# A change to a kernel

A Trainium2 kernel in raw Bass. Each change is traced through the code before it is run; then its result is given, and at the end why.

## The inputs

The reference program's inputs, by name, type and shape:

~~~text
x: float32 [8, 256, 256]
ctx_2048: float32 [8, 77, 512]
mask_BxS2_ik0: int32 [8, 77]
mask_BxS2_if0: int32 [8, 77]
L0_xattn_b: float32 [1]
L0_ffn_gate_w: float32 [256, 8]
L0_ffn_Wg: float32 [8, 256, 704]
L0_ffn_Wu: float32 [8, 256, 704]
L0_ffn_Wd: float32 [8, 704, 256]
L0_ffn_Sg: float32 [256, 352]
L0_ffn_Su: float32 [256, 352]
L0_ffn_Sd: float32 [352, 256]
L1_xattn_W_in: float32 [256, 256]
L1_xattn_b_in: float32 [256]
L1_xattn_g_res: float32 [256]
L1_xattn_g_init: float32 [512]
L1_ffn_gate_w: float32 [32, 256]
L1_ffn_e_bias: float32 [32]
L1_ffn_up_w: float32 [32, 128, 256]
L1_ffn_down_w: float32 [32, 256, 128]
L1_ffn_shared_up_w: float32 [512, 256]
L1_ffn_shared_down_w: float32 [256, 512]
~~~

## The kernel

This version passes the check below. Parts that the changes do not touch are left out, as marked.

~~~python
from contextlib import ExitStack
import numpy as np
import concourse.bass as bass
from concourse import mybir
F32 = mybir.dt.float32
BF16 = mybir.dt.bfloat16
I32 = mybir.dt.int32
U32 = mybir.dt.uint32
ALU = mybir.AluOpType
ACT = mybir.ActivationFunctionType
AX = mybir.AxisListType
P = 128
B, S, D = 8, 256, 256
NT = B * S // P
NG = NT // 4
KV = 77
NH, DH = 8, 32
E0, I0, IS0 = 8, 704, 352
E1 = 32
NBLK = NT * 2 + E0 - 1
WE = 4 * I0 + 6 * D
WSH = 4 * IS0 + 3 * D
SC = 4
TOPK = 6
RW = 300
# ... lines 26 to 28 left out
TRASH = P * P + P
LOW = -3.0e38
EARLY = 12
LATE = NT - EARLY
EPS = 1e-5
RSQ_MAGIC = 1597463007.0
CI = 0
CL = CI + P
CT = CL + 77
CT2 = CT + 77
CIO = CT2 + 512
CTC = CIO + NBLK
CJ = CTC + 2
CTR = CJ + 1
CIM = CTR + P
CLO = CIM + 16
CT6 = CLO + 64
CT0 = CT6 + NT
NC_ = CT0 + NT
# ... lines 48 to 72 left out
class Queue:
    def __init__(self, sem):
        self.sem, self.count, self.items, self.met = sem, 0, [], {}
    def __call__(self, fn, *after, sig=True):
        for w in after:
            if w is None:
                continue
            sem, value = w
            if self.met.get(sem.name, 0) < value:
                self.met[sem.name] = value
                self.items.append((None, sem, value))
        self.items.append((fn, self.sem if sig else None, 1))
        if sig:
            self.count += 1
        return (self.sem, self.count)
    def wait(self, w):
        sem, value = w
        if self.met.get(sem.name, 0) < value:
            self.met[sem.name] = value
            self.items.append((None, sem, value))
    def dma(self, fn, sem, value, *after):
        self(fn, *after, sig=False)
        self.items[-1] = (fn, sem, 16)
        return (sem, value)
    def begin(self):
        self.parts, self.common = [], self.items
        self.at = self.count, dict(self.met)
    def part(self):
        self.count, self.met, self.items = self.at[0], dict(self.at[1]), []
    def keep(self, limit):
        self.parts.append((limit, self.items))
    def run(self, eng, items):
        for fn, sem, value in items:
            if fn is None:
                eng.wait_ge(sem, value)
            else:
                ins = fn(eng)
                if sem is not None:
                    ins.then_inc(sem, value)
    def choose(self, eng, n, parts):
        limit, items = parts[0]
        if len(parts) == 1:
            self.run(eng, items)
            return
        with eng.If(n <= limit):
            self.run(eng, items)
        with eng.Else():
            self.choose(eng, n, parts[1:])
    def issue(self, eng):
        self.run(eng, self.common)
        self.choose(eng, self.n, self.parts)
def build(nc, x, ctxt, mask, plT, b0, gate0, w0, w0s, winT, b_in, g_res, g_init, gate1, e_bias, w1, consts, out):
    xd = x.rearrange("b (s p) d -> p (b s) d", p=P)
    od = out.rearrange("b (s p) d -> p (b s) d", p=P)
    DX = nc.dram_tensor("sorted_x", (NBLK * P, RW0), F32).ap()
    DY = nc.dram_tensor("sorted_y", (TRASH0 + B * S * 2, D), F32).ap()
    DS = nc.dram_tensor("patches", (2, KV + 1, B * D), F32).ap()
    DX1 = nc.dram_tensor("rows_in", (P * P + 1, RW), F32).ap()
    DY1 = nc.dram_tensor("rows_out", (TRASH + B * S * TOPK, D), F32).ap()
    with ExitStack() as st:
        def alloc(st, name, shape, dt=F32):
            return st.enter_context(nc.sbuf_tensor(name, shape, dt))
        def sb(name, shape, dt=F32):
            return alloc(st, name, shape, dt)
        def sem(name):
            return st.enter_context(nc.semaphore(name))
        pe, act, dve, pool, sp = (Queue(sem("s_" + n)) for n in ("pe", "act", "dve", "pool", "sp"))
        X = sb("X", [P, NT, D])
        CC = sb("CC", [P, NC_])
        IDB = sb("IDB", [P, P], BF16)
        TRB = sb("TRB", [P, P], BF16)
        ONB = sb("ONB", [P, P], BF16)
        EB = sb("EB", [P, 32])
# ... lines 146 to 148 left out
        GR = sb("GR", [P, 2])
        BNS = sb("BNS", [P, 4, 6])
        MV = sb("MV", [P, NT, 2])
        VE = sb("VE", [P, NT])
        RS = sb("RS", [P, NT])
        RT = sb("RT", [P, NT])
        RI = sb("RI", [P, NT], I32)
        RI2 = sb("RI2", [P, NT], I32)
        R2 = sb("R2", [P, NT])
        XT = sb("XT", [P, 2, 2, P])
        XTR = sb("XTR", [P, 2, 2, P])
        M8 = sb("M8", [P, 8])
        RD = sb("RD", [P, 8])
        PR = sb("PR", [P, 4, NT])
        SLOT = sb("SLOT", [P, 2, NT], U32)
        TAB = sb("TAB", [1, NBLK], I32)
        PB = st.enter_context(nc.psum_tensor("PB", [P, 8, 512], F32))
        s_x = [sem(f"s_x{i}") for i in range(NG)]
        s_in = {n: sem("s_in_" + n) for n in ("cc", "b0", "ctx0", "ctx1", "mask", "pl", "sm", "gi", "bin", "win", "ws", "w5", "w4", "dp")}
        s_w = [sem(f"s_w{i}") for i in range(4)]
        s_w1 = [sem(f"s_w1{i}") for i in range(5)]
        s_row = [sem(f"s_row{i}") for i in range(NG)]
        s_pad = sem("s_pad")
        s_xb = [sem(f"s_xb{i}") for i in range(6)]
        s_yb = [sem(f"s_yb{i}") for i in range(16)]
        s_y6 = [sem(f"s_y6{i}") for i in range(9)]
        s_xs = [sem(f"s_xs{i}") for i in range(3)]
        s_zero, s_spill, s_out = (sem(n) for n in ("s_zero", "s_spill", "s_out"))
        s_sc = [sem(f"s_sc{i}") for i in range(NG)]
        s_ga = [sem(f"s_ga{i}") for i in range(4)]
        ident = CC[:, CI:CI + P]
        one = ExitStack()
        WS = sb("WS", [P, WSH])
        WK = sb("WK", [P, 5152])
        BIG = alloc(one, "BIG", [P, E0, WE])
        ROOM = BIG[:, 5:8, :].rearrange("p e c -> p (e c)")
        CX = ROOM[0:KV, 0:4096].rearrange("k (b d) -> k b d", b=B)
        A = ROOM[:, 4096:8320]
        DPA = ROOM[0:KV + 1, 8320:10368].rearrange("k (b d) -> k b d", b=B)
        SELA = ROOM[0:KV + 1, 10368:12416]
        MB = ROOM[:, 12416:13032]
        SS = WK[:, 0:2 * NH * KV].rearrange("p (a h k) -> p a h k", a=2, h=NH)
        PT = WK[0:KV, 1232:2256]
        OT = WK[:, 2256:2512].rearrange("p (h d) -> p h d", h=NH)
        KB = WK[:, 2512:3744].rearrange("p (b c h k) -> p b c h k", b=2, c=2, h=4)
        VA = WK[0:KV, 3744:4272].rearrange("k (b h d) -> k b h d", b=2, h=NH)
        XN = WK[:, 4272:4784].rearrange("p (a d) -> p a d", a=2)
        MI = WK[:, 0:B * KV].bitcast(I32)
        XNA = BIG[:, 4, 0:NT * RW0].rearrange("p (t d) -> p t d", t=NT)
        PLT = WK[0:KV, 4784:4792]
        PLI = WK[0:KV, 4792:4800].bitcast(I32)
        GI = WK[0:KV, 4800:5056]
        def load(name, k, dst, src, q=sp, *after):
            return q.dma(lambda e: e.dma_start(dst, src), s_in[name], 16 * k, *after)
# ... lines 203 to 219 left out
        t_w = [sp.dma(lambda e, j=j: e.dma_start(BIG[:, j, :], w0[j]), s_w[j], 16) for j in range(4)]
        def whole(steps):
            while True:
                try:
                    next(steps)
                except StopIteration as end:
                    return end.value
        def rsqrt_steps(v, y, *after):
# ... lines 228 to 232 left out
            for k in range(3):
                y0 = ri2.bitcast(F32) if k == 0 else y
                yield 0
                t = dve(lambda e, y0=y0: e.scalar_tensor_tensor(rt, y0, -0.5, y0, ALU.mult, ALU.mult), t)
# ... lines 237 to 241 left out
        def rsqrt(v, y, *after):
            return whole(rsqrt_steps(v, y, *after))
        t_idb = dve(lambda e: e.tensor_copy(IDB[:], ident), t_cc)
        t_trb = dve(lambda e: e.tensor_copy(TRB[:], CC[:, CTR:CTR + P]), t_cc)
# ... lines 246 to 252 left out
        def stats(tile, *after):
            k = len(bn) % 4
            t = dve(lambda e: e.bn_stats(BNS[:, k, :], X[:, tile, :]), *after, bn[-4] if len(bn) > 3 else None)
            bn.append(dve(lambda e: e.bn_aggr(MV[:, tile, :], BNS[:, k, :]), t))
            return bn[-1]
        T_RS = {}
        behind = []
        def tick(n=1):
            for _ in range(n):
                if behind and next(behind[0], 2) == 2:
                    behind.pop(0)
        def finish():
            while behind:
                tick()
        def norm_steps(g, t, to, scale):
            a, b = 4 * g, 4 * g + 4
            t = dve(lambda e: e.tensor_scalar(VE[:, a:b], MV[:, a:b, 1], EPS, None, ALU.add), t)
            yield 0
            t = yield from rsqrt_steps(VE[:, a:b], RS[:, a:b], t)
            if scale is not None:
                yield 0
                t = dve(lambda e: e.tensor_scalar(R2[:, a:b], RS[:, a:b], scale, None, ALU.mult), t)
            to[g] = t
        def first_norm(g):
            for i in range(4 * g, 4 * g + 4):
                dve(lambda e, i=i: e.bn_stats(BNS[:, i % 4, :], X[:, i, :]), t_x[g], *bn[-4:])
            for i in range(4 * g, 4 * g + 4):
                t = dve(lambda e, i=i: e.bn_aggr(MV[:, i, :], BNS[:, i % 4, :]), (dve.sem, dve.count - 3))
                bn.append(t)
            behind.append(norm_steps(g, t, T_RS, float(DH) ** -0.5))
        PLB = A[0:KV, 256:256 + B * P].rearrange("k (b p) -> k b p", b=B)
        ROW = A[:, 1280:1280 + B * KV].rearrange("p (u k) -> p u k", u=2)
        HIT = A[:, 1900:1900 + B * KV].rearrange("p (u k) -> p u k", u=2)
        MK = A[:, 2520:2536].rearrange("p (k b) -> p k b", k=2)
        MKB = A[:, 2540:2540 + 16 * KV].rearrange("p (k b j) -> p k b j", k=2, b=B)
        CS = A[0:KV, 3780:3780 + 6 * B].rearrange("k (b s) -> k b s", b=B)
        CM = A[0:KV, 3830:3830 + 2 * B].rearrange("k (b s) -> k b s", b=B)
        CV = A[0:KV, 3850:3858]
        CR = A[0:KV, 3860:3868]
        F = {}
        def job_row(u):
            if u == 0:
                t = dve(lambda e: e.tensor_copy(PLT, PLI), t_pl)
                F["plb"] = dve(lambda e: e.tensor_copy(PLB, PLT.unsqueeze(2).broadcast_to([KV, B, P])), t, t_z)
            for b in range(4):
                t = pe(lambda e, b=b: e.matmul(PB[:, 7, b * KV:(b + 1) * KV], PLB[:, 4 * u + b, :],
                                               CC[0:KV, CT:CT + KV], start=True, stop=True), F["plb"], t_cc,
                       F.get("b7"))
            F["b7"] = dve(lambda e: e.tensor_scalar(ROW[:, u, :], PB[:, 7, 0:4 * KV], -1.0, None, ALU.add), t)
        def job_neg():
            t = dve(lambda e: e.tensor_scalar(HIT, ROW, 0.0, float(S), ALU.is_lt, ALU.mult), F["b7"])
            F["row"] = dve(lambda e: e.tensor_tensor(ROW, ROW, HIT, ALU.add), t)
        def job_mark(k):
            t = dve(lambda e: e.tensor_scalar(HIT, ROW, CC[:, CTC + k:CTC + k + 1], None, ALU.is_equal), F["row"])
            t = dve(lambda e: e.tensor_reduce(MK[:, k, :], HIT.rearrange("p u (b k) -> p (u b) k", k=KV), AX.X,
                                              ALU.max), t)
            F["mk"] = dve(lambda e: e.tensor_copy(MKB[:, k, :, :], MK[:, k, :].unsqueeze(2).broadcast_to([P, B, KV])), t)
            if k == 1:
                F["one"] = dve(lambda e: e.memset(SELA, 1.0))
        def job_cnt(q):
            for b in (2 * q, 2 * q + 1):
                for k in range(2):
                    t = pe(lambda e, b=b, k=k: e.matmul(
                        PB[0:KV, 7, (b % 2) * S:(b % 2 + 1) * S], MKB[:, k, b, :],
                        CC[:, CT2 + k * S:CT2 + (k + 1) * S], start=(k == 0), stop=(k == 1)), F["mk"], F["b7"])
            s = SELA[0:KV, q * 512:(q + 1) * 512]
            F["b7"] = dve(lambda e: e.tensor_scalar(s, PB[0:KV, 7, :], -1.0, 0.0, ALU.add, ALU.max), t, F["one"])
            F["sel"] = dve(lambda e: e.tensor_scalar(s, s, float(KV - 1), CC[0:KV, CJ:CJ + 1],
                                                     ALU.min, ALU.is_equal), F["b7"])
        def job_cstat(q):
            for b in (2 * q, 2 * q + 1):
                t = dve(lambda e, b=b: e.bn_stats(CS[:, b, :], CX[:, b, :]), *t_cx)
            for b in (2 * q, 2 * q + 1):
                t = dve(lambda e, b=b: e.bn_aggr(CM[:, b, :], CS[:, b, :]), t)
            F["cm"] = t
        def job_crs():
            t = dve(lambda e: e.tensor_tensor(CV, CM[:, :, 0], CM[:, :, 0], ALU.mult), F["cm"])
            t = dve(lambda e: e.tensor_tensor(CV, CV, CM[:, :, 1], ALU.add), t)
            t = dve(lambda e: e.tensor_scalar(CV, CV, EPS, None, ALU.add), t)
            F["cr"] = rsqrt(CV, CR, t)
        HP = A[0:KV, 256:256 + 1024].rearrange("k (q b d) -> k q b d", q=2, b=2)
        def job_hp(q):
            for b in range(2):
                F["hp"] = dve(lambda e, b=b: e.scalar_tensor_tensor(
                    HP[:, q % 2, b, :], CX[:, 2 * q + b, 0:D], CR[:, 2 * q + b:2 * q + b + 1], GI,
                    ALU.mult, ALU.mult), F["cr"], t_gi, F["mk"], F.get(("dp", q - 2)))
        def job_dp(q):
            F[("dp", q)] = pe(lambda e: e.matmul(PB[0:KV, 7, :], CC[0:KV, CL:CL + KV],
                                                 HP[:, q % 2, :, :].rearrange("k b d -> k (b d)"),
                                                 start=True, stop=True), F["hp"], F["b7"])
            F["b7"] = act(lambda e: e.activation(DPA[0:KV, 2 * q:2 * q + 2, :].rearrange("k b d -> k (b d)"),
                                                 PB[0:KV, 7, :], ACT.Copy), F[("dp", q)])
# ... lines 345 to 349 left out
        TK = [{} for _ in range(NT)]
        def tk(i, what):
            return TK[i].get(what) if 0 <= i < NT else None
        def att_keys(b):
            for c in range(2):
                t = pe(lambda e, c=c: e.transpose(PB[:, 0, c * 80:c * 80 + KV], CX[:, b, c * P:(c + 1) * P],
                                                  CC[0:KV, CI:CI + KV]), t_cx[b > 1], t_cc, tk(2 * b - 1, "kb"), F.get(("n2", 0)))
            for j in range(4):
                t2 = act(lambda e, j=j: e.activation(
                    KB[32 * j:32 * j + 32, b % 2, :, j, :],
                    PB[32 * j:32 * j + 32, 0, 0:160].rearrange("p (c k) -> p c k", c=2)[:, :, 0:KV], ACT.Copy),
                    t, t_kb0, tk(2 * b - 3, "L"))
            for i in (2 * b, 2 * b + 1):
                TK[i]["kb"] = F["kb"] = t2
        def att_values(b):
            t3 = pool(lambda e: e.tensor_scalar(
                VA[:, b % 2, :, 0:DH], CX[:, b, D:2 * D].rearrange("k (h d) -> k h d", h=NH), 1.0, 0.0,
                ALU.mult, ALU.add), t_va0, t_cx[b > 1], tk(2 * b - 3, "pv"))
            for i in (2 * b, 2 * b + 1):
                TK[i]["va"] = t3
        def att0(i):
            g = TK[i]
            g["xn"] = dve(lambda e: e.tensor_scalar(XN[:, i % 2, :], X[:, i, :], MV[:, i, 0:1], R2[:, i:i + 1],
                                                    ALU.subtract, ALU.mult), T_RS[i // 4], tk(i - 2, "tq"))
        def att1(i):
            g = TK[i]
            for c in range(2):
                g["tq"] = pe(lambda e, c=c: e.transpose(PB[:, 1, c * P:(c + 1) * P], XN[:, i % 2, c * P:(c + 1) * P],
                                                        ident), g["xn"], tk(i - 1, "xt"), F.get(("n2", 1)))
            g["xt"] = F["xt"] = act(lambda e: e.activation(XT[:, i % 2, :, :].rearrange("p c t -> p (c t)"), PB[:, 1, 0:D],
                                                 ACT.Copy), g["tq"], tk(i - 2, "L"))
            if i % 2 == 0:
                att_keys(i // 2)
# ... lines 383 to 400 left out
        def att2x(i):
            s = SS[:, i % 2, :, :]
            TK[i]["ex"] = act(lambda e: e.activation(s, s, ACT.Exp), TK[i]["s2"])
        def att3(i):
            g = TK[i]
            for h in range(NH):
                g["tp"] = pe(lambda e, h=h: e.transpose(PB[0:KV, 4 + h // 4, (h % 4) * P:(h % 4 + 1) * P],
                                                        SS[:, i % 2, h, :], ident), g["ex"], tk(i - 1, "pt"))
            g["pt"] = act(lambda e: e.activation(PT, PB[0:KV, 4:6, :].rearrange("p u c -> p (u c)"), ACT.Copy),
                          g["tp"], tk(i - 1, "pv"))
# ... lines 411 to 426 left out
        def att5(i):
            TK[i]["st"] = stats(i, TK[i]["o2"])
            tick()
        T_R2 = {}
        N2 = [{} for _ in range(NT)]
        def n2(i, what):
            return N2[i].get(what) if 0 <= i < NT else None
        def router1(i):
            N2[i]["xn"] = dve(lambda e: e.tensor_scalar(XNA[:, i, 0:D], X[:, i, :], MV[:, i, 0:1], RS[:, i:i + 1],
                                                        ALU.subtract, ALU.mult), T_R2[i // 4])
        def router2(i):
            g, k = N2[i], i % 2
            for c in range(2):
                t = pe(lambda e, c=c: e.transpose(PB[:, k, 256 + c * P:256 + (c + 1) * P],
                                                  XNA[:, i, c * P:(c + 1) * P], ident),
                       g["xn"], F["xt"] if k else F["kb"], n2(i - 2, "xt"))
            g["xt"] = F["n2", k] = act(lambda e: e.activation(XTR[:, k, :, :].rearrange("p c t -> p (c t)"),
                                                              PB[:, k, 256:512], ACT.Copy), t, n2(i - 2, "r"))
        def router3(i):
            for c in range(2):
                N2[i]["r"] = pe(lambda e, c=c: e.matmul(PB[:, 6, 264 + i * 8:264 + (i + 1) * 8], XTR[:, i % 2, c, :],
                                                        G0[:, c, :], start=(c == 0), stop=(c == 1)),
                                N2[i]["xt"], t_sm, F["o1"])
        r1_at, r3_at = {}, {}
        for i in range(NT):
            n = 9 + i if i < 8 else 13 + i // 2
            r1_at.setdefault(n, []).append(i)
            r3_at.setdefault(n + (3 if i < 7 else 2), []).append(i)
        first_norm(0)
        finish()
# ... lines 457 to 459 left out
        for n in range(NT + 7):
            if 0 <= n - 1 < NT:
                att2(n - 1)
            if n < NT:
                att1(n)
            for i in r3_at.get(n, ()):
                router3(i)
            if 0 <= n - 3 < NT:
                att4(n - 3)
            if 0 <= n - 2 < NT:
                att3(n - 2)
            for i in r1_at.get(n - 1, ()):
                router2(i)
            if 0 <= n - 1 < NT:
                att2x(n - 1)
            if 0 <= n - 4 < NT:
                att5(n - 4)
            if n % 2 == 0 and n < NT:
                att_values(n // 2)
            if n % 4 == 3 and n + 1 < NT:
                finish()
            tick()
# ... lines 482 to 484 left out
            if n < len(jobs):
                for f, *a in jobs[n]:
                    f(*a)
            if n % 4 == 3 and 4 <= n < NT + 4:
                behind.append(norm_steps(n // 4 - 1, TK[n - 4]["st"], T_R2, None))
                if n > NT:
                    finish()
            if n % 4 == 1 and n > 8:
                finish()
            for i in r1_at.get(n, ()):
                router1(i)
        t_att = TK[NT - 1]["st"]
# ... lines 497 to 500 left out
        def bc(ap, n):
            return ap.unsqueeze(len(ap.shape)).broadcast_to([*ap.shape, n])
        def iota(n, m=NT):
            return CC[:, CIO:CIO + n].unsqueeze(1).broadcast_to([P, m, n])
# ... lines 505 to 510 left out
        MM = WK[:, 1536:1600].bitcast(BF16).rearrange("p (t e) -> p t e", t=NT)
        TT = WK[:, 1600:1728].rearrange("p (t e) -> p t e", t=NT)
        NB_ = WK[:, 1728:1736]
        BS = WK[:, 1736:1744]
        BB = WK[:, 1744:1752]
        SF = WK[:, 1752:1784].rearrange("p (k t) -> p k t", k=2)
        T1 = WK[:, 1784:1912]
        T2 = WK[0:1, 1912:1912 + NBLK * 8].rearrange("p (i e) -> p i e", e=8)
        TF = WK[0:1, 2224:2224 + NBLK]
        Z = {}
        def routing():
# ... lines 522 to 542 left out
            PRE = PB[:, 5, 0:128].rearrange("p (t e) -> p t e", t=NT)
# ... lines 544 to 578 left out
        XS = WK[:, 1536:1536 + 3 * RW0].rearrange("p (a d) -> p a d", a=3)
        SGB = WK[:, 2316:2316 + 704]
        HB = WK[:, 3020:3020 + 1536].rearrange("p (a c) -> p a c", a=2)
        XLATE = WK[:, 4556:5068].rearrange("p (a d) -> p a d", a=2)
        DEST = WK[:, 5068:5068 + NBLK].bitcast(U32)
        DT = WK[:, 5108:5112].rearrange("p (a k) -> p a k", a=2)
        YS = WK[:, 0:512].rearrange("p (a d) -> p a d", a=2)
        HTB = WK[:, 512:512 + 768]
# ... lines 587 to 589 left out
        LB = EARLY + NBLK - 1
        R = [dict() for _ in items]
        def r(n, what):
            return R[n].get(what) if 0 <= n < len(R) else None
        def fetch(n):
            kind, i = items[n]
            if kind == "b":
                R[n]["x"] = sp.dma(lambda e: e.dma_start(XS[:, i % 3, :], DX[i * P:(i + 1) * P, :]), s_xs[i % 3],
                                   16 * (i // 3 + 1), *t_sc, *((r(n - 3, "tx"), r(n - 3, "to")) if i >= 3 else ()), Z["tab"])
            if kind == "s" and i >= EARLY:
                R[n]["x"] = dve(lambda e: e.tensor_scalar(XLATE[:, i % 2, :], X[:, i, :], MV[:, i, 0:1], RS[:, i:i + 1],
                                                          ALU.subtract, ALU.mult), r(n - 2, "tx"), F["hp"])
        def turn_x(n):
            kind, i = items[n]
            src = XS[:, i % 3, :] if kind == "b" else XNA[:, i, :] if i < EARLY else XLATE[:, i % 2, :]
            for c in range(2):
                R[n]["tx"] = pe(lambda e, c=c: e.transpose(PB[:, 6, c * P:(c + 1) * P], src[:, c * P:(c + 1) * P],
                                                           ident), r(n, "x"), r(n - 1, "xt"), Z["lg"])
            R[n]["xt"] = act(lambda e: e.activation(XT[:, n % 2, :, :].rearrange("p c t -> p (c t)"), PB[:, 6, 0:D],
                                                    ACT.Copy), R[n]["tx"], r(n - 2, "up1"))
        def target(n):
            kind, i = items[n]
            if kind == "b":
                t = dve(lambda e: e.tensor_scalar(DT[:, i % 2, 0:1], XS[:, i % 3, D:D + 1], float(-i * P),
                                                  CC[:, CJ:CJ + 1], ALU.add, ALU.not_equal), R[n]["x"])
                t1 = dve(lambda e: e.tensor_scalar(DT[:, i % 2, 1:2], CC[:, CJ:CJ + 1], float(i * P),
                                                   XS[:, i % 3, D + 1:D + 2], ALU.add, ALU.max))
                R[n]["to"] = dve(lambda e: e.tensor_tensor(DEST[:, i:i + 1], DT[:, i % 2, 0:1], DT[:, i % 2, 1:2],
                                                           ALU.add), t, t1)
        def up(n):
            kind, i = items[n]
            if kind == "b":
# ... lines 622 to 626 left out
                def wsl(a, b):
                    return BIG[:, bass.ds(regs[i], 1), a:b].rearrange("p e c -> p (e c)")
                width, halves = I0, 2
            else:
                def wsl(a, b):
                    return WS[:, a:b]
# ... lines 633 to 665 left out
                def wsl(a, b):
                    return BIG[:, bass.ds(regs[i], 1), a:b].rearrange("p e c -> p (e c)")
                base, nch = 4 * I0, 6
            else:
                def wsl(a, b):
                    return WS[:, a:b]
# ... lines 672 to 688 left out
        N = len(items)
# ... lines 690 to 709 left out
        def clear_rows(k):
            sp.dma(lambda e: e.dma_start(
                DX1[1 + 4 * P * k:1 + 4 * P * (k + 1), :].rearrange("(n p) d -> p n d", p=P),
                consts[:, NC_:NC_ + RW].unsqueeze(1).broadcast_to([P, 4, RW])), s_pad, 16 * (k + 1))
# ... lines 714 to 728 left out
        W1E = sb("W1E", [P, E1, 512])
        W1S = sb("W1S", [P, SC, 512])
        XTA = sb("XTA", [P, 2, NT * P])
        XR = sb("XR", [P, NT, RW])
        R16 = sb("R16", [P, 4096])
        WIN = sb("WIN", [P, 2, D])
        XQ = sb("XQ", [P, 4, D])
        GY = sb("GY", [P, 4, 2, D])
        XTW = sb("XTW", [P, 2, 2, P])
        SC_ = sb("SC_", [P, 2, 4, 32])
        XTB = sb("XTB", [P, 3, 2, 2, P])
        MB1 = sb("MB1", [P, 1568])
        for q_ in (act, dve, pool, sp):
            q_.wait(t_f0)
        DP = R16[0:KV + 1, 0:B * D].rearrange("k (b d) -> k b d", b=B)
        SELT = R16[0:KV + 1, 2048:4096]
        XB = R16[:, 0:12 * RW].rearrange("p (a c) -> p a c", a=12)
        SG, HF = (WK[:, 1024 * k:1024 * k + 1024].rearrange("p (a c) -> p a c", a=2) for k in range(2))
# ... lines 747 to 750 left out
        SCW = WK[:, 4140:5152]
        YB = (WS[:, 0:2048].rearrange("p (a d) -> p a d", a=8), GY[:].rearrange("p a k d -> p (a k) d"))
        POS, EBK, WT = (MB1[:, k * P:(k + 1) * P] for k in range(3))
        DST = MB1[:, 384:512].bitcast(U32)
        OH = MB1[:, 512:768].rearrange("p (a t e) -> p a t e", a=2, t=4)
        K8 = MB1[:, 768:832].rearrange("p (a t e) -> p a t e", a=2, t=4)
        KK = MB1[:, 832:840].rearrange("p (a t) -> p a t", a=2)
# ... lines 758 to 760 left out
        TABE = MB1[0:1, 1104:1232].bitcast(I32)
        CUR = MB1[:, 1232:1264]
        ONF = MB1[:, 1264:1392]
        FREE = MB1[:, 1392:1424]
        SCAN = MB1[:, 1424:1568].rearrange("p (a c) -> p a c", a=3)
        EV = MB1[:, 832 + 8:840 + 8]
# ... lines 767 to 772 left out
        def load_experts(q):
            sp.dma(lambda e: e.dma_start(
                W1E[:, 8 * q:8 * q + 8, :], w1[SC + 8 * q:SC + 8 * q + 8].rearrange("c p n -> p c n")), s_w1[q], 16)
        yd = DY[TRASH0:TRASH0 + B * S * 2, :].rearrange("(t p k) d -> t p k d", p=P, k=2)
        H3 = {}
        BK = {1: (R[LB]["sg"],), 3: (R[LB]["h"],)}
        def bank(i):
            return (1, 3)[i % 2] if i < 4 else 2 + i % 2
        def gather(i):
            t = sp.dma(lambda e: e.dma_start(GY[:, i % 4, :, :], yd[i]), s_ga[i % 4], 16 * (i // 4 + 1), *t_ys,
                       H3.get(("g", i - 4)))
            H3[("y", i)] = t
        def scaled(i, t, dst):
            H3[("q", i)] = dve(lambda e: e.tensor_scalar(dst, X[:, i, :], MV[:, i, 0:1], RS[:, i:i + 1],
                                                         ALU.subtract, ALU.mult), t, H3.get(("tq", i % 4)))
        def turned(i, src):
            b = bank(i)
            for c in range(2):
                t = pe(lambda e, c=c: e.transpose(PB[:, b, c * P:(c + 1) * P], src[:, c * P:(c + 1) * P], ident),
                       H3[("q", i)], *BK.get(b, ()))
            H3[("tq", i % 4)] = t
            return b, t
# ... lines 795 to 819 left out
            def turn(i):
                k, t = turned(i, XQ[:, i % 4, :])
                H3[("x", i)] = act(lambda e: e.activation(XP(i).rearrange("p c t -> p (c t)"), PB[:, k, 0:D], ACT.Copy),
                                   t, H3.get(("m", i - 4)))
                BK[k] = (H3[("x", i)],)
            def mul(i):
                o, k = PB[:, bank(i), D:2 * D], bank(i)
                for c in range(2):
                    pe(lambda e, c=c: e.matmul(o, XP(i)[:, c, :], WIN[:, c, :], start=(c == 0), stop=False),
                       H3[("x", i)], H3["win"], *BK[k])
                t = pe(lambda e: e.matmul(o, SELT[:, i * P:(i + 1) * P], DP[:, i // 2, :], start=False, stop=True),
                       t_dp)
                H3[("m", i)] = t
                t = dve(lambda e: e.tensor_tensor(X[:, i, :], X[:, i, :], o, ALU.add), t)
                BK[k] = (t,)
                return stats(i, t)
# ... lines 836 to 843 left out
        def XP(i):
            return (XTW if i % 4 < 2 else XTR)[:, i % 2, :, :]
        def prep(g):
# ... lines 847 to 854 left out
            def turn(i):
                k, t = turned(i, XR[:, i, 0:D])
                H3[("xt", i)] = act(lambda e: e.activation(XTA[:, :, i * P:(i + 1) * P],
                                                           PB[:, k, 0:D].rearrange("p (c t) -> p c t", c=2), ACT.Copy), t)
                BK[k] = (H3[("xt", i)],)
            def rout(i):
                k = bank(i)
                for c in range(2):
                    t = pe(lambda e, c=c: e.matmul(PB[:, k, 256:288], XTA[:, c, i * P:(i + 1) * P], G1[:, c, :],
                                                   start=(c == 0), stop=(c == 1)), H3[("xt", i)], t_sm, *BK[k])
                H3[("r", g)] = act(lambda e: e.activation(SC_[:, g % 2, i % 4, :], PB[:, k, 256:288], ACT.Sigmoid), t,
                                   H3.get(("comb", g - 2)))
                BK[k] = (H3[("r", g)],)
            turn(a)
# ... lines 869 to 880 left out
        def room(n, w):
            a = at_[0]
            at_[0] += n * w
            return SCW[:, a:a + n * w].rearrange("p (t e) -> p t e", t=n)
# ... lines 885 to 909 left out
        def route(g):
            a, b = 4 * g, 4 * g + 4
            count = [0]
            def op(fn, *after):
                count[0] += 1
                return dve(fn, *after)
            def pace():
                return int(count[0] % 5 == 0)
# ... lines 918 to 934 left out
            def top(src, dst, k, t):
                for i in range(4):
                    t1 = op(lambda e, i=i: e.max(m8r[:, i, :], src[:, i, :]), t)
                yield pace()
                t1 = op(lambda e: e.memset(m8r[:, :, k:8], LOW), t1)
                yield 0
                for i in range(4):
                    t = op(lambda e, i=i: e.match_replace(dst[:, i, :], m8r[:, i, :], src[:, i, :], LOW), t1)
                yield pace()
                return t
# ... lines 945 to 952 left out
            pe(lambda e: e.matmul(PB[:, 5, 0:128], TRB[:], smb.rearrange("p t e -> p (t e)"), start=True, stop=False,
                                  skip_group_check=True), t, t_trb, t_onb, H3.get("base"))
            for i in range(4):
                t_rk = pe(lambda e, i=i: e.matmul(PB[:, 5, (i + 1) * 32:160], ONB[:],
# ... lines 957 to 973 left out
            def each(v):
                return v.unsqueeze(1).broadcast_to([P, 4, 32])
            t = op(lambda e: e.tensor_tensor(OVER, tot, FREE, ALU.subtract), t_rk, H3.get("base"))
            t_ge = op(lambda e: e.tensor_tensor(over, loc, each(FREE), ALU.is_ge))
            t = op(lambda e: e.tensor_tensor(wide, bc(OVER, 4), CC[:, CIM:CIM + 4].unsqueeze(1).broadcast_to([P, E1, 4]),
# ... lines 979 to 1019 left out
        def slot(*gens):
            live = [x for x in gens if x is not None]
            while live:
                for x in list(live):
                    if next(x, 1):
                        live.remove(x)
# ... lines 1026 to 1028 left out
        def prepare():
            yield from combine(0)
            for g in range(NG):
                yield from attend(g)
                yield from prep(g)
                done.add(("s", g))
                if g + 1 < NG:
                    yield from combine(g + 1)
        def routes():
            for g in range(NG):
                while ("s", g) not in done:
                    yield 1
                yield from route(g)
                done.add(("e", g))
        def until(what, *gens):
            while what not in done:
                slot(*gens)
        after_steps, route_steps = prepare(), routes()
# ... lines 1047 to 1056 left out
        last1 = (R[N - 1]["dn"], R[N - 1]["y"])
        for q_ in (act, dve, pool):
            for t in last1:
                q_.wait(t)
        for t in (R[N - 1]["sg"], R[N - 1]["h"], R[N - 1]["hta"], R[N - 1]["xt"], R[N - 1]["y"], *BK[1], *BK[3]):
            pe.wait(t)
        route_init()
        units = [(c, g) for g in range(NG) for c in range(SC)]
        rec = [dict() for _ in units]
        drained = [None] * NG
        def up1(n):
            c, g = units[n]
            b, q, o = n % 2, rec[n], rec[n - 2] if n >= 2 else {}
            for k in range(2):
                q["up"] = pe(lambda e, k=k: e.matmul(PB[:, b, :], W1S[:, c, k * P:(k + 1) * P],
                                                     XTA[:, k, g * 512:g * 512 + 512], start=(k == 0), stop=(k == 1)),
                             t_w1s, H3[("xt", 4 * g + 3)], o.get("sg"))
            q["sg"] = act(lambda e: e.activation(SG[:, b, :], PB[:, b, :], ACT.Relu), q["up"], o.get("h"))
            q["h"] = act(lambda e: e.activation(HF[:, b, :], SG[:, b, :], ACT.Square), q["sg"], o.get("dn"))
        def down1(n):
            c, g = units[n]
            b, q = n % 2, rec[n]
            for t4 in range(4):
                q["dn"] = pe(lambda e, t4=t4: e.matmul(
                    PB[:, 6 + t4 // 2, (t4 % 2) * D:(t4 % 2 + 1) * D],
                    HF[:, b, t4 * P:(t4 + 1) * P], W1S[:, c, 256:512],
                    start=(c == 0 and t4 % 2 == 0), stop=(c == SC - 1), skip_group_check=True),
                    q["h"], drained[g - 1] if g and c == 0 else None)
            if c == SC - 1:
                xs = X[:, 4 * g:4 * g + 4, :]
# ... lines 1087 to 1102 left out
        PAGES = EV[0:1, 5:6].bitcast(I32)
        t_pages = dve(lambda e: e.tensor_copy(PAGES, EV[0:1, 1:2]), H3["base"])
        queues = pe, act, dve, pool, sp
        def read_pages(q):
            def load_(e):
                q.n = e.value_load(PAGES, min_val=0, max_val=P)
            q(load_, t_pages, sig=False)
        for q_ in queues:
            read_pages(q_)
        NPR = P // 2
        G = [dict() for _ in range(NPR)]
        MQ, XL_, YT = {}, {}, {}
        exp_of = {}
        def pr(s, what):
            return G[s].get(what) if 0 <= s < NPR else None
        def fetch1(s):
            a = 2 * s % 12
            XL_[2 * s] = XL_[2 * s + 1] = sp.dma(lambda e: e.dma_start(
                XB[:, a:a + 2, :], DX1[1 + 2 * s * P:1 + (2 * s + 2) * P, :].rearrange("(n p) d -> p n d", p=P)),
                s_xb[s % 6], 16 * (s // 6 + 1), H3[("m", NT - 1)], *[(s_row[g], 16 * 24) for g in range(NG)],
                pr(s - 6, "T"), MQ.get((s - 6) // 2))
        def turn1(s):
            for j in range(2):
                for k in range(2):
                    G[s]["T"] = pe(lambda e, j=j, k=k: e.transpose(
                        PB[:, s % 2, (2 * j + k) * P:(2 * j + k + 1) * P], XB[:, (2 * s + j) % 12, k * P:(k + 1) * P],
                        ident), XL_[2 * s + j], pr(s - 2, "xt"), rec[-2 + s % 2]["sg"])
            G[s]["xt"] = act(lambda e: e.activation(XTB[:, s % 3, :, :, :].rearrange("p a k t -> p (a k t)"),
                                                    PB[:, s % 2, :], ACT.Copy), G[s]["T"], pr(s - 3, "U"))
        def meta1(q):
            a, m = 4 * q, q % 2
            xb = XB[:, a % 12:a % 12 + 4, :]
            ready = [XL_[b] for b in range(a, a + 4)]
            t = dve(lambda e: e.tensor_tensor(K8[:, m, :, :], xb[:, :, RK:RK + 8], bc(POS[:, a:a + 4], 8), ALU.is_gt),
                    t_meta, *ready)
            t2 = dve(lambda e: e.tensor_tensor(OH[:, m, :, :], iota(32, 4), bc(EBK[:, a:a + 4], 32), ALU.is_equal))
            t = dve(lambda e: e.tensor_reduce(KK[:, m, :], K8[:, m, :, :], AX.X, ALU.add), t)
            t2 = dve(lambda e: e.tensor_tensor(OH[:, m, :, :], OH[:, m, :, :], xb[:, :, RC:RC + 32], ALU.mult), t2)
            t1 = dve(lambda e: e.tensor_tensor(PT6[:, m, :], xb[:, :, RT6], POS[:, a:a + 4], ALU.max))
            t = dve(lambda e: e.tensor_tensor(DST[:, a:a + 4], PT6[:, m, :], KK[:, m, :], ALU.add), t, t1)
            MQ[q] = dve(lambda e: e.tensor_reduce(WT[:, a:a + 4], OH[:, m, :, :], AX.X, ALU.add), t2)
        def w1e(b, lo, hi):
            return W1E[:, bass.ds(exp_of[b], 1), lo:hi].rearrange("p e c -> p (e c)")
        def up2(s):
            for j in range(2):
                b = 2 * s + j
                pe(lambda e, b=b: exp_of.__setitem__(b, e.value_load(TABE[0:1, b:b + 1], min_val=0, max_val=E1 - 1)),
                   t_tabe, *(t_w1e if s == 0 else ()), sig=False)
                for k in range(2):
                    G[s]["U"] = pe(lambda e, b=b, j=j, k=k: e.matmul(
                        PB[:, 4 + s % 2, j * P:(j + 1) * P], XTB[:, s % 3, j, k, :], w1e(b, k * P, (k + 1) * P),
                        start=(k == 0), stop=(k == 1)), G[s]["xt"], pr(s - 2, "sg"), H3["base"], t_meta)
            G[s]["sg"] = act(lambda e: e.activation(SG1[:, s % 2, :], PB[:, 4 + s % 2, 0:256], ACT.Relu), G[s]["U"],
                             pr(s - 2, "h"), t_meta)
        def mid2(s):
            for j in range(2):
                b = 2 * s + j
                G[s]["h"] = dve(lambda e, b=b, j=j: e.scalar_tensor_tensor(
                    H1[:, s % 2, j * P:(j + 1) * P], SG1[:, s % 2, j * P:(j + 1) * P], WT[:, b:b + 1],
                    SG1[:, s % 2, j * P:(j + 1) * P], ALU.mult, ALU.mult), G[s]["sg"], pr(s - 2, "HT"), MQ[s // 2])
        def turnh(s):
            for j in range(2):
                G[s]["HT"] = pe(lambda e, j=j: e.transpose(PB[:, 6 + s % 2, j * P:(j + 1) * P],
                                                           H1[:, s % 2, j * P:(j + 1) * P], ident),
                                G[s]["h"], pr(s - 2, "ht"), drained[NG - 1])
            G[s]["ht"] = dve(lambda e: e.tensor_copy(HT1[:, s % 3, :, :].rearrange("p b c -> p (b c)"),
                                                     PB[:, 6 + s % 2, 0:256]), G[s]["HT"], pr(s - 3, "D"))
        def down2(s):
            for j in range(2):
                b = 2 * s + j
                G[s]["D"] = pe(lambda e, b=b, j=j: e.matmul(PB[:, 2 + s % 2, j * D:(j + 1) * D], HT1[:, s % 3, j, :],
                                                            w1e(b, 256, 512), start=True, stop=True),
                               G[s]["ht"], pr(s - 2, "y"), *BK[2], *BK[3])
            b = 2 * s
            G[s]["y"] = act(lambda e, b=b: e.activation(YB[b // 8 % 2][:, b % 8:b % 8 + 2, :].rearrange("p a d -> p (a d)"),
                                                   PB[:, 2 + s % 2, :], ACT.Copy), G[s]["D"], YT.get(b - 16),
                            YT.get(b - 15), H3[("g", NT - 1)])
            for b in (2 * s, 2 * s + 1):
                YT[b] = pool.dma(lambda e, b=b: e.indirect_dma_start(
                    out=DY1, out_offset=bass.IndirectOffsetOnAxis(ap=DST[:, b:b + 1], axis=0),
                    in_=YB[b // 8 % 2][:, b % 8, :], in_offset=None), s_yb[b % 16], 16 * (b // 16 + 1), G[s]["y"], MQ[s // 2])
        Y6 = ([XTA[:].rearrange("p a t -> p (a t)")[:, 1536 * k:1536 * k + 1536] for k in range(2)]
              + [XR[:].rearrange("p t c -> p (t c)")[:, 1536 * k:1536 * k + 1536] for k in range(3)]
              + [W1E[:].rearrange("p e c -> p (e c)")[:, 1536 * k:1536 * k + 1536] for k in range(4)])
        y6d = DY1[TRASH:TRASH + B * S * TOPK, :].rearrange("(t p k) d -> t p (k d)", p=P, k=TOPK)
        last6, ends = {}, {}
        def place(i):
            return i % 5 if i < 12 else i - 7
        def fetch6(i):
            pages = 24 * (i // 4 + 1) + 31
            last6[("l", i)] = sp.dma(
                lambda e: e.dma_start(Y6[place(i)], y6d[i]), s_y6[place(i)], 16 * (i // 5 + 1 if i < 12 else 1),
                last6.get(i - 5) if i < 12 else G[last_pair[0]]["D"], rec[-1]["up"],
                *([YT[b] for b in range(pages - 15, pages + 1)] if i < 12 else
                  [YT[2 * last_pair[0] - 14 + k] for k in range(16)]))
        def sum_dve(i):
            y = Y6[place(i)]
            t = dve(lambda e: e.tensor_tensor(y[:, 0:3 * D], y[:, 0:3 * D], y[:, 3 * D:6 * D], ALU.add), last6[("l", i)])
            t = dve(lambda e: e.tensor_tensor(y[:, 0:D], y[:, 0:D], y[:, D:2 * D], ALU.add), t)
            yield
            t = dve(lambda e: e.tensor_tensor(y[:, 0:D], y[:, 0:D], y[:, 2 * D:3 * D], ALU.add), t)
            last6[i] = ends[i] = dve(lambda e: e.tensor_tensor(X[:, i, :], X[:, i, :], y[:, 0:D], ALU.add), t)
            yield
        def sum_pe(i):
            bank_ = i % 8
            o = PB[:, bank_, 0:D]
            for k in range(TOPK):
                last6[i] = pe(lambda e, k=k: e.matmul(o, ident, Y6[place(i)][:, k * D:(k + 1) * D], start=(k == 0),
                                                      stop=False), last6[("l", i)], *free_after)
            t = pe(lambda e: e.matmul(o, ident, X[:, i, :], start=False, stop=True), drained[NG - 1])
            ends[i] = act(lambda e: e.activation(X[:, i, :], o, ACT.Copy), t)
        def store(i):
            sp.dma(lambda e: e.dma_start(od[:, i:i + 2, :], X[:, i:i + 2, :]), s_out, 8 * i + 16, ends[i], ends[i + 1])
        COMMON, PAIRS = 55, (56, 58, NPR)
        fetch_at = {33: 0, 34: 1, 35: 2, 36: 3, 45: 4, 46: 5, 47: 6, 48: 7, 55: 8, 56: 9, 57: 10, 58: 11}
        sum_at = {36: 0, 38: 1, 40: 2, 42: 3, 48: 4, 50: 5, 52: 6, 54: 7, 60: 8, 62: 9}
        running = [None]
        def step(s, n_pairs, fetched):
            if 0 <= s - 3 < n_pairs:
                down2(s - 3)
            if s + 1 < n_pairs:
                turn1(s + 1)
                if (s + 1) % 2 == 0:
                    meta1((s + 1) // 2)
            for k in [k for k in range(fetched, min(s + 8, n_pairs)) if pr(k - 6, "T") is not None]:
                fetch1(k)
                fetched = k + 1
            if 0 <= s < n_pairs:
                up2(s)
            if 0 <= s - 1 < n_pairs:
                mid2(s - 1)
                turnh(s - 1)
            if s in fetch_at:
                fetch6(fetch_at[s])
            if running[0] is not None:
                whole(running[0])
                running[0] = None
                i = sum_at[s - 1]
                if i % 2 == 1:
                    store(i - 1)
            if s in sum_at and s + 1 < n_pairs + 3:
                running[0] = sum_dve(sum_at[s])
                next(running[0])
            return fetched
        def finish_with(n_pairs, fetched):
            for s in range(COMMON, n_pairs + 3):
                fetched = step(s, n_pairs, fetched)
            free_after.extend(G[n_pairs - j][k] for j in (1, 2) for k in ("xt", "y", "sg", "ht"))
            last_pair[0] = n_pairs - 1
            for i in range(8, NT):
                if ("l", i) not in last6:
                    fetch6(i)
            left = [i for i in range(8, NT) if i not in ends]
            for i in left[::2]:
                sum_pe(i)
                whole(sum_dve(i + 1))
                store(i)
        for s in range(6):
            fetch1(s)
        fetched, free_after, last_pair = 6, [], [0]
        for s in range(-1, COMMON):
            fetched = step(s, PAIRS[1], fetched)
        whole(running[0])
        running[0] = None
        store(6)
        for q_ in queues:
            q_.begin()
        shared_state = (G, MQ, XL_, YT, last6, ends)
        before = [[dict(x_) for x_ in G]] + [dict(d) for d in shared_state[1:]]
        for n_pairs in PAIRS:
            for d, old in zip(shared_state[1:], before[1:]):
                d.clear()
                d.update(old)
            for d, old in zip(G, before[0]):
                d.clear()
                d.update(old)
            free_after.clear()
            for q_ in queues:
                q_.part()
            finish_with(n_pairs, fetched)
            for q_ in queues:
                q_.keep(2 * n_pairs)
        with nc.Block() as block:
            @block.tensor
            def _(e):
                pe.issue(e)
            @block.vector
            def _(e):
                dve.issue(e)
            @block.scalar
            def _(e):
                act.issue(e)
            @block.gpsimd
            def _(e):
                pool.issue(e)
            @block.sync
            def _(e):
                sp.issue(e)
                e.wait_ge(s_out, 8 * NT)
def rows(a):
    return np.moveaxis(a.reshape(*a.shape[:-2], 2, P, a.shape[-1]), -3, -2).reshape(*a.shape[:-2], P, -1)
def weights_l0(i):
    d = np.asarray(i["L0_ffn_Wd"])
    d = np.concatenate([d, np.zeros((E0, 6 * P - I0, D), np.float32)], 1).reshape(E0, 6, P, D)
    w = [rows(np.asarray(i["L0_ffn_Wg"])), rows(np.asarray(i["L0_ffn_Wu"])), d.transpose(0, 2, 1, 3).reshape(E0, P, -1)]
    s = np.asarray(i["L0_ffn_Sd"])
    s = np.concatenate([s, np.zeros((3 * P - IS0, D), np.float32)], 0).reshape(3, P, D).transpose(1, 0, 2)
    ws = [rows(np.asarray(i["L0_ffn_Sg"])), rows(np.asarray(i["L0_ffn_Su"])), s.reshape(P, -1)]
    return np.concatenate(w, 2), np.concatenate(ws, 1)
def chunks_l1(i):
    u = np.concatenate([np.asarray(i["L1_ffn_shared_up_w"]), np.asarray(i["L1_ffn_up_w"]).reshape(E1 * P, D)], 0)
    d = np.concatenate([np.asarray(i["L1_ffn_shared_down_w"]).T,
                        np.asarray(i["L1_ffn_down_w"]).transpose(0, 2, 1).reshape(E1 * P, D)], 0)
    u = u.T.reshape(2, P, SC + E1, P).transpose(2, 1, 0, 3).reshape(SC + E1, P, 2 * P)
    return np.ascontiguousarray(np.concatenate([u, d.reshape(SC + E1, P, D)], 2))
def kernel(**inputs):
# ... lines 1319 to 1322 left out
    def split_rows(a):
        return np.ascontiguousarray(a.reshape(2, P, -1).transpose(1, 0, 2))
# ... lines 1325 to 1335 left out
    for name, a in given.items():
        a = np.ascontiguousarray(a)
        arrays[f"in_{name}"] = a
        args.append(nc.dram_tensor(f"in_{name}", a.shape, _mybir.dt.from_np(a.dtype), kind="ExternalInput").ap())
    args.append(nc.dram_tensor("out_x", (B, S, D), _mybir.dt.float32, kind="ExternalOutput").ap())
# ... lines 1341 to 1344 left out
~~~

## The check

Each version is built for the chip and then run in the instruction-level simulator with its race detector on. The run must end, and the outputs must be finite and agree with the reference within bounds. A version can fail by a data race, a semaphore race, a deadlock, NaN or inf, wrong values, a read of memory that it has not written, or a refusal by the build. The simulator fills memory that was never written with NaN and refuses most reads of bytes that still belong to an earlier tile.

## Change 1, to the kernel above

~~~diff
--- before.py
+++ after.py
@@ -171,7 +171,7 @@
         s_pad = sem("s_pad")
         s_xb = [sem(f"s_xb{i}") for i in range(6)]
         s_yb = [sem(f"s_yb{i}") for i in range(16)]
-        s_y6 = [sem(f"s_y6{i}") for i in range(9)]
+        s_y6 = [sem(f"s_y6{i}") for i in range(11)]
         s_xs = [sem(f"s_xs{i}") for i in range(3)]
         s_zero, s_spill, s_out = (sem(n) for n in ("s_zero", "s_spill", "s_out"))
         s_sc = [sem(f"s_sc{i}") for i in range(NG)]
@@ -1183,16 +1183,16 @@
                     in_=YB[b // 8 % 2][:, b % 8, :], in_offset=None), s_yb[b % 16], 16 * (b // 16 + 1), G[s]["y"], MQ[s // 2])
         Y6 = ([XTA[:].rearrange("p a t -> p (a t)")[:, 1536 * k:1536 * k + 1536] for k in range(2)]
               + [XR[:].rearrange("p t c -> p (t c)")[:, 1536 * k:1536 * k + 1536] for k in range(3)]
-              + [W1E[:].rearrange("p e c -> p (e c)")[:, 1536 * k:1536 * k + 1536] for k in range(4)])
+              + [W1E[:].rearrange("p e c -> p (e c)")[:, 1536 * k:1536 * k + 1536] for k in range(6)])
         y6d = DY1[TRASH:TRASH + B * S * TOPK, :].rearrange("(t p k) d -> t p (k d)", p=P, k=TOPK)
         last6, ends = {}, {}
         def place(i):
-            return i % 5 if i < 12 else i - 7
+            return i % 5 if i < 10 else i - 5
         def fetch6(i):
             pages = 24 * (i // 4 + 1) + 31
             last6[("l", i)] = sp.dma(
-                lambda e: e.dma_start(Y6[place(i)], y6d[i]), s_y6[place(i)], 16 * (i // 5 + 1 if i < 12 else 1),
-                last6.get(i - 5) if i < 12 else G[last_pair[0]]["D"], rec[-1]["up"],
+                lambda e: e.dma_start(Y6[place(i)], y6d[i]), s_y6[place(i)], 16 * (i // 5 + 1 if i < 10 else 1),
+                last6.get(i - 5) if i < 10 else G[last_pair[0]]["D"], rec[-1]["up"],
                 *([YT[b] for b in range(pages - 15, pages + 1)] if i < 12 else
                   [YT[2 * last_pair[0] - 14 + k] for k in range(16)]))
         def sum_dve(i):
@@ -1204,7 +1204,7 @@
             last6[i] = ends[i] = dve(lambda e: e.tensor_tensor(X[:, i, :], X[:, i, :], y[:, 0:D], ALU.add), t)
             yield
         def sum_pe(i):
-            bank_ = i % 8
+            bank_ = i // 2
             o = PB[:, bank_, 0:D]
             for k in range(TOPK):
                 last6[i] = pe(lambda e, k=k: e.matmul(o, ident, Y6[place(i)][:, k * D:(k + 1) * D], start=(k == 0),
@@ -1214,8 +1214,8 @@
         def store(i):
             sp.dma(lambda e: e.dma_start(od[:, i:i + 2, :], X[:, i:i + 2, :]), s_out, 8 * i + 16, ends[i], ends[i + 1])
         COMMON, PAIRS = 55, (56, 58, NPR)
-        fetch_at = {33: 0, 34: 1, 35: 2, 36: 3, 45: 4, 46: 5, 47: 6, 48: 7, 55: 8, 56: 9, 57: 10, 58: 11}
-        sum_at = {36: 0, 38: 1, 40: 2, 42: 3, 48: 4, 50: 5, 52: 6, 54: 7, 60: 8, 62: 9}
+        fetch_at = {33: 0, 34: 1, 35: 2, 36: 3, 45: 4, 46: 5, 47: 6, 48: 7, 55: 8, 57: 9}
+        sum_at = {36 + 4 * i: i for i in range(6)}
         running = [None]
         def step(s, n_pairs, fetched):
             if 0 <= s - 3 < n_pairs:
@@ -1234,25 +1234,25 @@
                 turnh(s - 1)
             if s in fetch_at:
                 fetch6(fetch_at[s])
-            if running[0] is not None:
-                whole(running[0])
-                running[0] = None
-                i = sum_at[s - 1]
-                if i % 2 == 1:
-                    store(i - 1)
-            if s in sum_at and s + 1 < n_pairs + 3:
+            if s in sum_at:
                 running[0] = sum_dve(sum_at[s])
                 next(running[0])
+            if s - 2 in sum_at:
+                whole(running[0])
+            if s - 3 in sum_at and sum_at[s - 3] % 2:
+                store(sum_at[s - 3] - 1)
             return fetched
         def finish_with(n_pairs, fetched):
             for s in range(COMMON, n_pairs + 3):
                 fetched = step(s, n_pairs, fetched)
             free_after.extend(G[n_pairs - j][k] for j in (1, 2) for k in ("xt", "y", "sg", "ht"))
             last_pair[0] = n_pairs - 1
+            if n_pairs + 2 < 59:
+                store(4)
             for i in range(8, NT):
                 if ("l", i) not in last6:
                     fetch6(i)
-            left = [i for i in range(8, NT) if i not in ends]
+            left = [i for i in range(6, NT) if i not in ends]
             for i in left[::2]:
                 sum_pe(i)
                 whole(sum_dve(i + 1))
@@ -1262,9 +1262,6 @@
         fetched, free_after, last_pair = 6, [], [0]
         for s in range(-1, COMMON):
             fetched = step(s, PAIRS[1], fetched)
-        whole(running[0])
-        running[0] = None
-        store(6)
         for q_ in queues:
             q_.begin()
         shared_state = (G, MQ, XL_, YT, last6, ends)
@@ -1281,7 +1278,7 @@
                 q_.part()
             finish_with(n_pairs, fetched)
             for q_ in queues:
-                q_.keep(2 * n_pairs)
+                q_.keep(0)
         with nc.Block() as block:
             @block.tensor
             def _(e):
~~~

### Trace

**Step 1. The hunks.**
- `s_y6`: 9 to 11 semaphores.
- `Y6`: six 1536-column pieces of `W1E` in place of four, 2 + 3 + 6 = 11 buffers.
- `place`: `i % 5` below 10, else `i - 5`. `fetch6` uses the same boundary for count and waits; the `YT` test stays `i < 12`.
- `sum_pe`: bank `i // 2` in place of `i % 8`.
- `fetch_at`: 8 at 55, 9 at 57; 10 and 11 are dropped. `sum_at`: {36:0, 40:1, 44:2, 48:3, 52:4, 56:5}.
- `step`: the first half of a sum runs at s, the rest at s+2, the store at s+3.
- `finish_with`: an extra `store(4)` if `n_pairs + 2 < 59`; `left` begins at 6.
- After the common loop: the closing `whole` and `store(6)` are gone.
- `q_.keep(0)` in place of `keep(2 * n_pairs)`.

**Step 2. Semaphores and buffers.** The printed allocations give 5 + 4 + 14 + 4 + 5 + 4 + 1 + 6 + 16 + 11 + 3 + 3 + 4 + 4 = 84 semaphores. The Trainium skill's overview gives 256 per NeuronCore, so two more fit. `W1E` is [P, 32, 512], 16384 columns; six pieces end at 9216. No new SBUF is allocated. `place(10)` = 5 and `place(15)` = 10, both inside 11 entries.

**Step 3. Load counts.** Places 0..4 are used by i and i+5: i = 0 gives 16·1 and i = 5 gives 16·2 on `s_y6[0]`; i = 9 gives 32 on `s_y6[4]`. Tiles 10..15 have one use each, value 16. Can two loads on one semaphore be in flight together? The second waits on `last6.get(i - 5)`, and that sum itself waited on the first load's full count. So only one transfer at a time is in flight on each `s_y6` semaphore.

**Step 4. Does each `last6[i - 5]` exist at record time?** A `None` would silently drop the wait.
- Tile 5, s = 46: `last6[0]`. Sum 0 starts at 36 and `whole` ends it at 38. Present.
- Tile 6, s = 47: sum 1 starts at 40, ends at 42. Present.
- Tile 7, s = 48: sum 2 ends at 46.
- Tile 8, s = 55: sum 3 ends at 50.
- Tile 9, s = 57: sum 4 ends at 54.

All five waits are recorded.

**Step 5. Generator handling.** At s = 36 `running[0] = sum_dve(0)` and `next` records two adds. At 38 `s - 2 in sum_at` holds and `whole` records the other two. Starts lie 4 apart, so nothing is overwritten before its end. At the end of the common part (s = 54) sum 4 has just been finished by `52 in sum_at`, so the removed closing `whole` had nothing left to do. Sum 5 starts at 56 inside each part and ends at 58. With `n_pairs` = 56 the loop is 55..58, so 58 is reached.

**Step 6. Stores.** `store(0)` is at s = 43 (sum 1 ended at 42), `store(2)` at 51 (sum 3 ended at 50), `store(4)` at 59. For 56 pairs the loop stops at 58, and `if n_pairs + 2 < 59` supplies it; for 58 the loop reaches 60, for 64 it reaches 66. `left` is [6..15], so `left[::2]` gives 6, 8, 10, 12, 14, each stored. Total 8 stores, 8·16 = 128 = `8 * NT`. The final `wait_ge` is met exactly. No `ends` key is missing: 0..4 come from the common part, 5 from the part, the rest from the loop.

**Step 7. Which part runs now?** `choose` tests `n <= limit` with limit 0. The count is the number of pages in use, and `route` needs at least 96 full pages' worth of rows (2048·6/128), so the test is false. The `Else` goes on to the second part, false again, and the last part is run unconditionally. Every run therefore takes 64 pairs, the part made for up to 128 pages. Is it a full computation? `len(parts) == 1` is the part with all pairs, so no page is skipped; the cost is time. Each engine makes the same choice from its own `q.n`, so the queues agree.

**Step 8. Are pages up to 127 usable?** `POS`, `EBK`, `WT` and `DST` have 128 columns, `TABE` 128 entries, and `DX1` holds `P * P + 1` rows, so `fetch1(63)` ends at row 1 + 128·128, in bounds. `clear_rows(k)` clears four pages a call; its calls, and the filling of the tables in `route` and `route_init`, are left out. The old last part served `n` up to P with the same accesses, and unused pages within a chosen part were always read too. Nothing printed shows an uncleared page.

**Step 9. 64 pairs by hand.** The common part was recorded with limit 58, so `fetched` = 58. At s = 55 `turn1(56)` comes first, then k runs 58..62 (`pr(56, "T")` exists); at s = 56 k = 63. `turn1(63)` and `meta1(31)` use `XL_` 124..127, all recorded. `up2(63)` is at s = 63, `down2(63)` at 66, the last step.

**Step 10. Data under the sums.** Tiles 8 and 9 wait on `YT[88..103]`; at s = 55 `down2(52)` has recorded up to 105. Tiles 10 and 11 still use `i < 12`: does page 103 suffice? After three groups there are 72 pages' worth of rows, so at most 71 full pages plus 32 partial ones, indices to 102, inside the bound the formula encodes. Tiles 12..15 wait on `YT[112..127]`, and earlier uses of each `s_yb` were waited on through `YT.get(b - 16)`.

**Step 11. `W1E` overwritten.** Tiles 10..15 are fetched in `finish_with`, after `last_pair[0] = n_pairs - 1`, and wait on `G[63]["D"]`. Could an earlier matmul still be reading `W1E`? The Trainium skill's TensorE page says that matmuls start and complete in program order, and this one is the last reader. Tiles 8 and 9 now go to places 3 and 4 in `XR`, protected by step 4 and by `rec[-1]["up"]`.

**Step 12. PSUM.** `sum_pe` uses banks 3, 4, 5, 6, 7 for 6, 8, 10, 12, 14, each once. `free_after` holds `xt` (banks 0, 1), `y` (2, 3), `sg` (4, 5), `ht` (6, 7) of pairs 62 and 63. Bank 3 is last read by `G[63]["y"]`, which is waited for. ScalarE reads bank 3 while PE writes bank 4: different banks, no collision. The [P, 256] output is 1 KiB, and `start=(k == 0)` opens each group alone in its bank.

**Step 13. X for tile 6.** It is now summed on PE under a wait on `drained[NG - 1]`. The drain lines are left out. VectorE is likely the drainer; group 1's drain would then precede group 3's on one in-order queue. The result waits on `t` and is stored on `ends[6]`, `ends[7]`.

**Step 14. Deadlock.** SP at s = 48 waits for sum 2 (recorded at 46), whose load went out at 35. At 55 it waits for `YT[103]` (`down2(51)`, step 54), needing pages fetched earlier on SP. At the end, `sum_pe(6)` needs only a load issued at 47, `free_after` and `drained[NG - 1]`. Every wait points backwards.

**Step 15. Weighing.** No fault was found. The riskiest new access is the load of tiles 10..15 over `W1E`, closed by `G[last_pair[0]]["D"]`. The remaining risk is the forced 64-pair part, whose page clearing and tables are partly unseen. The forecast is that the version passes, somewhat slower.

Verdict before the run: it passes the check (chance of passing: 85 in 100).

### Result

The version passed the check.

## Why change 1 passed

A near version failed with a data race:

~~~text
PsumBankConflict: PSUM bank conflict (core 0): PE WRITE(PB) and the earlier Activation READ(PB) both use PSUM bank 6, partitions 0-31, and nothing orders them: the earlier instruction is Activation instruction #544 and engine PE is only synchronized with Activation instructions through #543.
Prior Instruction I-15466 : ACT Activation wait:S[s_pe]>=2531 out=[dt.float32@X_set+1536:[[4096, 128], [1, 256]]] in=[dt.float32@PB_set+3072:[[4096, 128], [1, 256]], 0, 1, 0] func=ActivationFunctionType.Copy  update:S[s_act]++1
[cut]
~~~

From that version to this one:

~~~diff
--- before.py
+++ after.py
@@ -1205,5 +1205,5 @@
             yield
         def sum_pe(i):
-            bank_ = i % 8
+            bank_ = i // 2
             o = PB[:, bank_, 0:D]
             for k in range(TOPK):
~~~

`left` now begins at tile 6, so `left[::2]` gives five PE sums: 6, 8, 10, 12 and 14. Under `i % 8` they would take banks 6, 0, 2, 4 and 6. Under `bank_ = i // 2` they take 3, 4, 5, 6 and 7, each once.

Distinct banks are needed because `sum_pe` makes PE wait only for the load, `free_after` and `drained[NG - 1]`. None of these is the ScalarE copy of an earlier `sum_pe`.

The near version's message shows the reuse. ScalarE #544 reads `PB_set+3072`, which is 6·512, bank 6, and writes `X_set+1536`, which is 6·256, tile 6. The PE instruction is not printed; it is likely a matmul of `sum_pe(14)`, the only later sum in that bank. PE was synchronized with ScalarE only through #543, just before that copy.

In the passing kernel `i % 8` was safe because `left` began at 8 or later: at most 8, 10, 12 and 14, in banks 0, 2, 4 and 6.

The deciding rule comes from the message and from the Trainium skill's PSUM page: two engines' accesses to one bank and quadrant must be ordered. `free_after` covers the last uses of all eight banks by the final two pairs, so the first use of each new bank is ordered too.

On a chip. No chip run of this version is shown, and a pass in the simulator leaves that open.

The trace in hindsight. The forecast was right. Step 12 decided it: banks 3 to 7, each once, with `free_after` behind them. It did not note that the old `i % 8` would put tiles 6 and 14 in one bank, and step 15 ranked the `W1E` load as riskier.

Step 11 is false in "Tiles 8 and 9 now go to places 3 and 4": `i % 5 if i < 12` already gave 3 and 4; the tiles that moved are 10 and 11, from 0 and 1 to 5 and 6, and 12 to 15, from 5 to 8 to 7 to 10.

Other counts hold on recount, among them 84 semaphores in the printed allocations, stores at 43, 51 and 59, and 8·16 = 128. Steps 7 and 8 rested on left-out page counting, clearing and tables, and step 13 guessed the drainer. The pass settles those doubts for the tested input in the simulator.

To carry over. When a loop that picks PSUM banks from its index gets more iterations, list the bank of every trip. If a bank repeats, look for a wait on the previous reader of that bank before the new matmul.
